# Decoder layer: delta-rule attention, selective state-space scan, mixture of experts

A Trainium2 kernel in raw Bass, and a series of changes to it. Each change is traced through the code, then its result is given.

A Python model named `Plan` places every step on an engine, records PSUM bank turns, and yields one order per engine; each engine's block then plays its list. PSUM banks pass from TensorE to their readers and back through `s_full` and `s_free`, counted per turn. In the state-space part, the sync queue spreads rows into `bc`, Pool forms the inputs in `hst`, ScalarE forms the decays in `dA`, and the Vector engine scans. The Vector engine and Pool then each multiply one half of `hst`, and TensorE sums the states into PSUM. Attention buffers alternate by `x = b % 2`, and expert weights are split, stored to DRAM and fetched again through `w_ring`.

## The inputs

The reference program's inputs, by name, type and shape:

~~~text
x: float32 [4, 256, 256]
ctx_1024: float32 [4, 256, 128]
L0_attn_Wq: float32 [256, 256]
L0_attn_Wk: float32 [256, 256]
L0_attn_Wv: float32 [256, 256]
L0_attn_Wb: float32 [256, 16]
L0_attn_o_norm_weight: float32 [16]
L0_attn_Wo: float32 [256, 256]
L0_xattn_in_proj_w: float32 [256, 128]
L0_xattn_conv_w: float32 [256, 4]
L0_xattn_conv_b: float32 [256]
L0_xattn_x_proj_w: float32 [40, 256]
L0_xattn_dt_proj_w: float32 [256, 8]
L0_xattn_dt_proj_b: float32 [256]
L0_xattn_A_log: float32 [256, 16]
L0_xattn_D: float32 [256]
L0_ffn_shared_w1: float32 [2, 256, 176]
L0_ffn_shared_b1: float32 [2, 176]
L0_ffn_shared_w2: float32 [2, 176, 256]
L0_ffn_shared_b2: float32 [2, 256]
L0_ffn_routed_w1: float32 [16, 256, 176]
L0_ffn_routed_b1: float32 [16, 176]
L0_ffn_routed_w2: float32 [16, 176, 256]
L0_ffn_routed_b2: float32 [16, 256]
L0_ffn_centroids: float32 [16, 256]
L0_ffn_bias: float32 [16]
~~~

## The kernel

This version passes the check below. Parts that the changes do not touch are left out, as marked.

~~~python
from contextlib import ExitStack
import concourse.bass as bass
from concourse import mybir
F32 = mybir.dt.float32
BF16 = mybir.dt.bfloat16
F32R = mybir.dt.float32r
ALU = mybir.AluOpType
ACT = mybir.ActivationFunctionType
AX_X = mybir.AxisListType.X
P = 128
B, L, D = 4, 256, 256
T = B * L
KT = D // P
H, DH = 16, 16
HH = P // DH
C = 16
NC = L // C
W3 = 3 * C
CH = NC // 2
CLO = 2
BL = 2 * L
GB = 2
GT_ = GB * L
NG = B // GB
DM, DS, DC, DR = 128, 16, 4, 8
DI = 2 * DM
LP = L + DC - 1
NE, NSH, KR, DFF = 16, 2, 4, 176
NX = NE + NSH
FT = -(-NX * DFF // P)
FP = FT * P
EPS = 1e-5
LN2 = 0.6931471805599453
SCALE_LOG2 = 20
LN_EXP = "natural_log_exp_and_others"
HT = 2
TP = HT * DH
NT = P // TP
C_ID, C_BLK, C_E, C_MA, C_MP, C_BIAS = 0, 128, 256, 272, 288, 304
C_HM = C_BIAS + 6
C_HN = C_HM + HT
C_HE = C_HN + HT
BI_ONE, BI_EPS, BI_K, BI_Q, BI_TINY, BI_LESS = range(6)
C_ALL = C_HE + HT * C
TILE_K, TILE_KT, TILE_T, TILE_W = range(4)
TILE_U, TILE_S, TILE_G = TILE_K, TILE_KT, TILE_T
NREC = NC - 2
NITER = NG * DS
MID = 2
GATE_PARTS = 8
NT2 = NG * FT
HC = C // 2
PAD = C * C + C
NWS = 2
FREE = NSH * DFF // P
NHC = 5
RING = 8
HOP = 0.15
NBC = 4
BLOCK, FETCH = 256, 3.75
class Plan:
    def __init__(self):
        self.ops, self.turns, self.ins = {}, {}, {}
        self.order = {e: [] for e in ("pe", "act", "dve", "pool", "sp")}
    def op(self, engine, name, which, us, after=(), takes=(), frees=(), lag=0.0, ins=0):
        key = (engine, name, which)
        self.ops[key] = (us, lag, [a for a in after if a], list(takes), list(frees))
        self.ins[key] = ins
        return key
    def play(self, fixed, begin):
        users, way = {k: [] for k in self.ops}, {}
        for k, (_, _, after, _, _) in self.ops.items():
            for a in after:
# ... lines 74 to 91 left out
        def choice(k):
            at = max([done[a] + HOP * (a[0] != k[0]) for a in self.ops[k][2]] + [engine[k[0]]])
            banks = []
            for key in self.ops[k][3]:
                name = key[0]
                if name in fixed:
                    b = fixed[name](key)
                    at = max(at, bank_at[b])
                else:
                    free = [b for b in sorted(ring) if b not in banks]
                    b = min(free, key=lambda b: bank_at[b])
                    at = max(at, bank_at[b])
                banks.append(b)
            return at, banks
        while open_:
            ways = {k: choice(k) for k in open_}
            k = min(open_, key=lambda k: (ways[k][0], -way[k]))
            at, banks = ways[k]
            us, lag, _, takes, frees = self.ops[k]
            open_.remove(k)
            self.order[k[0]].append(k[1:])
            now, left_ins = at + (us if not self.ins[k] else 0.0), self.ins[k]
            while left_ins:
                n = min(left_ins, BLOCK - in_block)
                now += us * n / self.ins[k]
                in_block += n
# ... lines 118 to 127 left out
            for key in frees:
                if key[0] == "bank":
                    ring.add(key[1])
                    bank_at[key[1]] = done[k]
                else:
                    bank_at[self.turns[key][0]] = done[k]
            for n in users[k]:
                left[n] -= 1
                if not left[n]:
                    open_.append(n)
        self.done = done
def attention(op, b, on, wo):
    if b % 2:
        on = [*on, ("act", "tile_u", b - 1)]
    k = op("pe", "k", b, 1.9, on, takes=[("k", b)], ins=16)
    vt = op("dve", "vt", b, .8, [("act", "v", b), *([("pe", "UW1", b - 2)] if b >= 2 else [])])
    beta = op("sp", "beta", b, 2.0, [("sp", "beta_st", 0), *([("dve", "solve2", b - 2)] if b >= 2 else [])], lag=3.0)
    k = op("act", "k", b, .7, [k])
    ssk = op("pe", "ssk", b, 1.2, [k], takes=[("ssk", b)], ins=8)
    r = op("act", "kn", b, 1.5, [ssk, *wo], frees=[("ssk", b)])
    kn = op("dve", "kn", b, .8, [r], frees=[("k", b)])
    q = op("pe", "q", b, 1.9, [ssk], takes=[("q", b)], ins=16)
    q = op("act", "q", b, .7, [q, r])
    ssq = op("pe", "ssq", b, 1.2, [q], takes=[("ssq", b)], ins=8)
    qn = op("act", "qn", b, 1.5, [ssq, kn], frees=[("ssq", b)])
    qn = op("dve", "qn", b, .8, [qn], frees=[("q", b)])
    tile_k = op("act", "tile_k", b, 1.4, [kn])
    p, d, a = tile_k, qn, None
    for w in range(4):
        p = op("pe", f"P{w}", b, 1.5, [p, qn], takes=[(f"P{w}", b)], ins=128)
        d = op("dve", f"P{w}", b, .65, [p, d, beta])
        a = op("act", f"P{w}", b, .95, [d, a], frees=[(f"P{w}", b)])
    s = op("dve", "solve0", b, 7.5, [d])
    s = op("dve", "solve1", b, 6.4, [s])
    s = op("dve", "solve2", b, 1.9, [s, beta])
    tile_t = op("act", "tile_t", b, 1.4, [s])
    uw, w_, u_, gq, h_ = [], [], [], [], []
    for c in range(2):
        uw.append(op("pe", f"UW{c}", b, 1.9, [tile_t, a, vt, *uw], takes=[(f"UW{c}", b)], ins=256))
    for c in range(2):
        w_.append(op("dve", f"UW{c}", b, .9, [uw[c], *w_]))
        u_.append(op("act", f"UW{c}", b, .45, [w_[c], *u_], frees=[(f"UW{c}", b)]))
        p = op("pe", f"GQ{c}", b, 1.5, [w_[c], *gq], takes=[(f"GQ{c}", b)], ins=256)
        gq.append(op("dve", f"GQ{c}", b, 1.4, [p], frees=[(f"GQ{c}", b)]))
        h_.append(op("pe", f"H{c}", b, 1.4, [u_[c], *h_], takes=[(f"H{c}", b)], ins=256 if c == 0 else 224))
    tile_u = op("act", "tile_u", b, 1.4, [u_[1]])
    s = op("act", "H0", b, .25, [h_[0]])
    tile_s, base, o = [], [], []
    for c in range(1, NREC + 1):
        p = op("pe", f"S{c}", b, .4, [s, gq[c // CH], h_[c // CH]], ins=32)
        s = op("act", f"S{c}", b, .25, [p], frees=[(f"H{c // CH}", b)] * (c in (CH - 1, NREC)))
        if c in (CH - 1, NREC):
            tile_s.append(op("act", f"tile_s{c // CH}", b, .85, [s, h_[c // CH]]))
    for c in range(4):
        base.append(op("pe", f"base{c}", b, 1.05, [tile_u, *base], takes=[("O", b)] * (c == 0), ins=128))
    for c in range(2):
        o.append(op("pe", f"O{c}", b, 1.6, [base[3], tile_s[c], gq[1], *o], ins=224 + 32 * c))
    o = op("act", "O1", b, 1.25, [o[1]], frees=[("O", b)])
    ms = op("pe", "ms", b, 1.2, [o], takes=[("ms", b)])
    ms = op("act", "ms", b, 1.4, [ms], frees=[("ms", b)])
    on = op("dve", "on", b, .9, [ms])
    wo = op("pe", "wo", b, 2.0, [on], takes=[("wo", b)], ins=16)
    ln = op("dve", "ln", b, 2.1, [wo], frees=[("wo", b)])
    ln = op("act", "ln", b, .6, [ln])
    return on, wo, op("dve", "lnorm", b, 1.0, [ln])
def work():
# ... lines 194 to 206 left out
    for b in range(B):
        p = op("pe", "v", b, 1.9, [p, xe[-1] if b > 1 else None], takes=[("v", b)], ins=16)
        v.append(op("act", "v", b, .65, [p, silu[0]], frees=[("v", b)]))
    p = op("pe", "b", 0, 3.6, [p], takes=[("b", 0), ("b", 1)], ins=16)
    beta = op("act", "b", 0, 3.8, [p, *v, silu[1]], frees=[("b", 0), ("b", 1)])
    op("sp", "beta_st", 0, .6, [beta], lag=2.6)
    dt = op("pe", "dt_rows", 0, 6.7, silu, takes=[("xdbl", 0), ("xdbl", 1)])
    dtlo = op("act", "dtlo", 0, 1.8, [dt, beta])
    rows = op("dve", "rows", 0, 1.4, [dtlo], frees=[("xdbl", 0), ("xdbl", 1)])
    kept = op("sp", "rows", 0, .3, [rows], lag=2.6)
    zero = op("dve", "zero", 0, .5, [rows])
    pe_, act_, dve_ = dtlo, dtlo, rows
    for et in range(2):
        pe_ = op("pe", "dt", et, 2.0, [pe_, ("act", "tile_k", 0)], takes=[("dt", et, 0), ("dt", et, 1)])
        act_ = op("act", "dt", et, 7.3, [pe_, dve_] if et else [pe_], frees=[("dt", et, 0), ("dt", et, 1)])
        dve_ = op("pool", "dt", et, 10.4, [act_, kept])
    staged = []
    for g in range(FT):
        r = op("sp", "wraw", g, .3, [staged[g - NWS][1] if g >= NWS else None, ("pool", "dbu", g)], lag=3.5)
        h = op("act", "whi", g, .62, [r])
        lo = op("pool", "wlo", g, 1.3, [h])
        staged.append((lo, op("sp", "wst", g, .3, [lo], lag=4.0)))
    on, wo, lnorm = {}, {}, {}
    for b in range(B):
        on[b], wo[b], lnorm[b] = attention(op, b, [on[b - 2]] if b >= 2 else [eye], [wo[b - 2]] if b >= 2 else [])
    decay, add, scan, dbu, sums, y_out = None, {}, {}, {}, {}, []
    padd = {}
    for i in range(NITER):
        th, n = divmod(i, DS)
        bc = op("sp", "bc", i, .3, [kept, dbu.get(i - NBC), add.get(i - NBC), padd.get(i - NBC)], lag=4.5)
        decay = op("act", "decay0", i, .75, [dve_, zero, scan.get(i - 2), decay])
        decay = op("act", "decay1", i, .75, [decay])
        dbu[i] = op("pool", "dbu", i, 2.5, [bc, dve_, sums.get(i - NHC)])
        scan[i] = op("dve", "scan", i, 2.4, [decay, dbu[i]])
        add[i] = op("dve", "add", i, .7, [scan[i], bc])
        padd[i] = op("pool", "padd", i, 1.3, [scan[i], bc])
        sums[i] = op("pe", "sum", i, 2.05, [add[i], padd[i], sums.get(i - 1), *(y_out if n == 0 else [])],
                     takes=[("ysum", th, 0), ("ysum", th, 1)] * (n == 0), ins=8)
        if n == DS - 1:
            y_out = [op("dve", "y_out", th, 1.7, [sums[i], dve_],
                        frees=[("bank", 2), ("bank", 3)] if th == NG - 1 else [("ysum", th, 0), ("ysum", th, 1)])]
            y_done = y_out[0]
            if th == 0:
                y_first = y_done
    chain_end = [on[2], on[3]]
    sel = op("sp", "sel", 0, 1.0, [*chain_end, *[s[1] for s in staged[-NWS:]]], lag=4.0)
    outs, rel, lo_, hid, loads = {}, {}, {}, {}, {}
    normed, seq, out_seq = None, None, None
    mid_done = {}
    for th in range(NG):
        a = op("act", "gate", th, 3.9, [y_first if th == 0 else y_done, lnorm[2 * th], lnorm[2 * th + 1]])
        d = op("dve", "gate", th, 1.7, [a])
        p = op("pe", "yT", th, 2.0, [d], takes=[("yT", th, 0), ("yT", th, 1)])
        d = op("dve", "yT", th, 3.8, [p, normed], frees=[("yT", th, 0), ("yT", th, 1)])
        a = op("act", "yT", th, .6, [d])
        normed = d = op("dve", "ynorm", th, 2.0, [a])
        p = op("pe", "x3T", th, 2.0, [d], takes=[("x3T", th, 0), ("x3T", th, 1)])
        a3 = op("act", "x3T", th, 1.4, [p], frees=[("x3T", th, 0), ("x3T", th, 1)])
# ... lines 265 to 295 left out
PLAN = work()
def decoder_layer(nc, x_tok_d, x_t_d, ctx_t_d, wqkvb_d, onorm_d, wo_d, inproj_d, convw_d, convb_d, xproj_d,
# ... lines 298 to 301 left out
    scr_w = nc.dram_tensor("scr_w", (FT, P, 2, 2 * D), F32).ap()
    scr_x = nc.dram_tensor("scr_x", (2 * DS, T), F32).ap()
    scr_b = nc.dram_tensor("scr_b", (B, HH, BL), F32).ap()
    with ExitStack() as ctx:
        def sb(name, shape, dt=F32):
            return ctx.enter_context(nc.sbuf_tensor(name, shape, dt))
        def sem(name):
            return ctx.enter_context(nc.semaphore(name))
        def sems(name, n=2):
            return [sem(f"{name}{i}") for i in range(n)]
        bank = [ctx.enter_context(nc.psum_tensor(f"bank{i}", [P, 512], F32)) for i in range(8)]
# ... lines 313 to 335 left out
        ln_r = [sb(f"ln_r{g}", [P, 4]) for g in range(3)]
        b1 = sb("b1", [P, FT])
        cent = sb("cent", [P, KT, NE])
        ebias = sb("ebias", [P, NE])
        sig = sb("sig", [P, 4, NE])
        sc = sb("sc", [P, 4, NE])
        rank = sb("rank", [P, 4, NE])
        gsum = sb("gsum", [P, 4])
        g96 = sb("g96", [P, 4, 96])
        lmask = sb("lmask", [P, NE * NE])
        arena_s = sb("arena_s", [P, 2 * B * LP])
        arena_h = sb("arena_h", [P, 2 * NHC * GT_])
        bc = sb("bc", [P, NBC, 2, GT_])
        du = sb("du", [P, 2, T])
        delta = sb("delta", [P, 2, T])
        u = sb("u", [P, 2, T])
        layer = ctx.enter_context(ExitStack())
        def sb_of_layer(name, shape, dt=F32):
            return layer.enter_context(nc.sbuf_tensor(name, shape, dt))
        tiles = [[sb_of_layer(f"tiles{x}_{k}", [P, 2, 2, CH, HT, DH]) for k in range(4)] for x in range(2)]
# ... lines 356 to 366 left out
        b2 = sb_of_layer("b2", [NX, D])
        def w1_tile(i, part, kt):
            return w_ring[:, i % RING, part, P * kt:P * kt + P]
        def w2_tile(i, part):
            return w_ring[:, i % RING, part, D:2 * D]
        ident = const[:, C_ID:C_ID + P]
        blk = const[:, C_BLK:C_BLK + P]
        eye16 = const[:, C_E:C_E + C]
        mask_a = const[:, C_MA:C_MA + C]
        mask_p = const[:, C_MP:C_MP + C]
        head_mask = const[:, C_HM:C_HM + HT]
        head_minus = const[:, C_HN:C_HN + HT]
        head_eye = const[:, C_HE:C_HE + HT * C].rearrange("p (g n) -> p g n", g=HT)
        def bias_col(i):
            return const[:, C_BIAS + i:C_BIAS + i + 1]
        xpad = arena_s[:, 0:2 * B * LP].rearrange("p (e b l) -> p e b l", e=2, b=B)
        ctxT = bc[:, NBC - 1, :, :].rearrange("p k n -> p (k n)")
        dA = arena_s[:, 0:4 * GT_].rearrange("p (k n) -> p k n", k=2)
        sp_z = arena_h[:, 0:T]
        sp_w = arena_h[:, T:2 * T]
        sp_l = arena_h[:, 2 * T:3 * T]
        inproj = arena_h[:, 2 * T:2 * T + DI]
        xproj = arena_h[:, 2 * T + DI:2 * T + DI + 2 * 104].rearrange("p (e n) -> p e n", e=2)
        hst = [arena_h[:, 2 * GT_ * k:2 * GT_ * (k + 1)] for k in range(NHC)]
        rows, dtlo = du[0:2 * DS, 0, :], du[:, 1, :]
        def hcn(t):
            return t.rearrange("p (h c n) -> p h c n", h=2, c=NC)
        def hjn(t):
            return t.rearrange("p (h c n) -> p h c n", h=2, c=CH)
        def hcg(x):
            return tiles[x][TILE_K][:, :, :, :, :, :].rearrange("p a h c g n -> p (a h c) g n").rearrange("p (h c) g n -> p h c g n", h=2)
        def csn(t):
            return t.rearrange("p (c q) -> p c q", c=CLO)[:, :, 0:C * C].rearrange("p c (s n) -> p c s n", s=C)
        def flat(t):
            return t[:, :, :, :].rearrange("p h c n -> p (h c n)")
# ... lines 402 to 489 left out
        LD_SSM, LD_C, LD_ATT, LD_SEL = 8 * 16, 3 * 16, 3 * 16, 2 * 16
        def part(name):
            return slice(CH * int(name[-1]), CH * int(name[-1]) + CH)
        @block.sync
        def _(sp):
            def load(dst, src, s):
                sp.dma_start(dst, src).then_inc(s, 16)
# ... lines 497 to 510 left out
            def read(key):
                b_, n = turns[key]
                sp.wait_ge(s_full[b_], n + 1)
            def keep_beta():
                sp.wait_ge(s_sig, NG)
                for th in range(NG):
                    for half in range(2):
                        sp.dma_start(scr_b[GB * th:GB * th + GB, :, L * half:L * half + L].rearrange("b h l -> h b l"),
                                     at_g[th][HH * half:HH * half + HH, :].rearrange("h (b l) -> h b l", b=GB)).then_inc(s_bst, 16)
# ... lines 520 to 531 left out
            def keep_rows():
                sp.wait_ge(s_rows, NG)
                sp.dma_start(scr_x, rows).then_inc(s_xkept, 16)
            def spread_rows(i):
                th, n = divmod(i, DS)
                if i == 0:
                    sp.wait_ge(s_xkept, 16)
                    sp.wait_ge(s_u, 2)
                if i >= NBC:
                    sp.wait_ge(s_dbu, i - NBC + 1)
                    sp.wait_ge(s_hc, i - NBC + 1)
                    sp.wait_ge(s_hcp, i - NBC + 1)
                sp.dma_start(bc[:, i % NBC, :, :],
                             scr_x.rearrange("(k n) t -> n k t", k=2)[n, :, GT_ * th:GT_ * th + GT_].partition_broadcast(P)).then_inc(s_bc[i % NBC], 16)
            def fetch_raw(g):
                if g >= NWS:
                    sp.wait_ge(s_kept[g % NWS], 16 * (g // NWS))
                sp.dma_start(w_hl[g % NWS][:, 1, :].bitcast(F32), w12_d[g]).then_inc(s_raw[g % NWS], 16)
            def keep(g):
                sp.wait_ge(s_wlo, g + 1)
                sp.dma_start(scr_w[g], w_hl[g % NWS][:, :, :].bitcast(F32)).then_inc(s_kept[g % NWS], 16)
            def fetch(i):
                if i == 0:
                    for s in range(NWS):
                        sp.wait_ge(s_kept[s], 16 * ((FT - 1 - s) // NWS + 1))
                if i < RING:
                    read(("O", B - 2))
                    read(("O", B - 1))
                    for x in range(2):
                        sp.wait_ge(s_on[x], 2)
                else:
                    sp.wait_ge(s_hguse, i - RING + 1)
                sp.dma_start(w_ring[:, i % RING, :, :].bitcast(F32), scr_w[i % FT]).then_inc(s_wld[i % RING], 16)
            def fetch_sel():
                for s in range(NWS):
                    sp.wait_ge(s_kept[s], 16 * ((FT - 1 - s) // NWS + 1))
                for x in range(2):
                    sp.wait_ge(s_on[x], 2)
                load(sel[:, :], sel_d, s_ld_sel)
                load(b2[:, :], b2_d, s_ld_sel)
            def give_out(th):
                for n in range(4 * th, 4 * th + 4):
                    sp.wait_ge(s_last, n + 1)
                    sp.dma_start(out_d[P * n:P * (n + 1), :], xres[:, n, :]).then_inc(s_out, 16)
            for name, which in order["sp"]:
# ... lines 577 to 596 left out
        def _(pool):
# ... lines 598 to 604 left out
            def link(ins):
                chain[0] += 1
                ins.then_inc(s_pool, 1)
                pool.wait_ge(s_pool, chain[0])
            def softplus(et):
# ... lines 610 to 615 left out
                if et == 0:
                    pool.wait_ge(s_xkept, 16)
                pool.tensor_tensor(du[:, et, :], delta[:, et, :], u[:, et, :], ALU.mult).then_inc(s_du, 1)
            def split_lo(g):
                pool.wait_ge(s_whi, g + 1)
                w = w_hl[g % NWS]
                pool.tensor_tensor(w[:, 1, :], w[:, 1, :].bitcast(F32), w[:, 0, :], ALU.subtract).then_inc(s_wlo, 1)
            def inputs(i):
                th = i // DS
                if i == 0:
                    pool.wait_ge(s_du, 2)
                pool.wait_ge(s_bc[i % NBC], 16 * (i // NBC + 1))
                if i >= NHC:
                    last, n = divmod(i - NHC, DS)
                    if n < DS - 1:
                        pool.wait_ge(s_summed, i - NHC + 1 - last)
                    else:
                        for et in range(2):
                            b_, turn = turns[("ysum", last, et)]
                            pool.wait_ge(s_full[b_], turn + 1)
                pool.tensor_tensor(hst[i % NHC].rearrange("p (e t) -> p e t", e=2), du[:, :, GT_ * th:GT_ * th + GT_],
                                   bc[:, i % NBC, 0, :].unsqueeze(1).broadcast_to([P, 2, GT_]), ALU.mult).then_inc(s_dbu, 1)
            def add_states(i):
                pool.wait_ge(s_bc[i % NBC], 16 * (i // NBC + 1))
                pool.wait_ge(s_scan, i + 1)
                h = hst[i % NHC][:, GT_:2 * GT_]
                pool.tensor_tensor(h, h, bc[:, i % NBC, 1, :], ALU.mult).then_inc(s_hcp, 1)
            def hidden_lo(i):
                pool.wait_ge(s_hghi, i + 1)
                pool.tensor_tensor(hg_lo[i % 2][:, :], hrel[:, i % 2, :], hg_hi[i % 2][:, :], ALU.subtract).then_inc(s_hglo, 1)
# ... lines 646 to 657 left out
        def _(pe):
            def fill(key):
                b_, n = turns[key]
                if n:
                    pe.wait_ge(s_free[b_], n)
                return bank[b_]
            def filled(key, mm):
                mm.then_inc(s_full[turns[key][0]], 1)
            def conv_input(i):
                et, th = divmod(i, 2)
                pe.wait_ge(s_ld_ssm, LD_SSM)
                k = ("xe", i)
                filled(k, pe.matmul(fill(k)[:, :], inproj[:, P * et:P * et + P],
                                    ctxT[:, GT_ * th:GT_ * th + GT_], start=True, stop=True))
            def dt_rows():
                pe.wait_ge(s_u, 2)
                for th in range(NG):
                    k = ("xdbl", th)
                    o = fill(k)
                    for et in range(2):
                        mm = pe.matmul(o[0:104, :], xproj[:, et, :], u[:, et, GT_ * th:GT_ * th + GT_],
                                       start=(et == 0), stop=(et == 1))
                    filled(k, mm)
            def betas():
                pe.wait_ge(s_ld_c, LD_C)
                for th in range(NG):
                    k = ("b", th)
                    o = fill(k)
                    for kt in range(KT):
                        mm = pe.matmul(o[0:H, :], wqkvb[:, kt, 3 * D:3 * D + H], xT[:, kt, GT_ * th:GT_ * th + GT_],
                                       start=(kt == 0), stop=(kt == KT - 1))
                    filled(k, mm)
            def dt_all(et):
                pe.wait_ge(s_dtlo, NG)
                for th in range(NG):
                    k = ("dt", et, th)
                    filled(k, pe.matmul(fill(k)[:, :], dtproj[96:96 + DR, P * et:P * et + P],
                                        dtlo[96:96 + DR, GT_ * th:GT_ * th + GT_], start=True, stop=True))
            def sum_states(i):
                th, n = divmod(i, DS)
                pe.wait_ge(s_hc, i + 1)
                pe.wait_ge(s_hcp, i + 1)
                for et in range(2):
                    k = ("ysum", th, et)
                    o = fill(k) if n == 0 else bank[turns[k][0]]
                    mm = pe.matmul(o[:, :], ident, hst[i % NHC][:, GT_ * et:GT_ * et + GT_], start=(n == 0), stop=(n == DS - 1))
                    if n == DS - 1:
                        filled(k, mm)
                if n < DS - 1:
                    mm.then_inc(s_summed, 1)
            def products(o, at, x, k, half, c, moving, start, stop):
                for t in range(NT):
                    r = slice(TP * t, TP * t + TP)
                    w = hcg(x)[r, half, c, :, :] if k == TILE_K else tiles[x][k][r, c // CH, half, c % CH, :, :]
                    mm = pe.matmul(o[r, at], w.rearrange("p g n -> p (g n)"), moving[r],
                                   start=start, stop=stop, skip_group_check=True)
                return mm
# ... lines 715 to 838 left out
            def x3_columns(th):
                for n in range(2):
# ... lines 841 to 847 left out
                    filled(k, mm)
            def gates(th, part):
                if part == 0:
                    if th == 0:
# ... lines 852 to 886 left out
            def out_bank(th, tt):
                return bank[turns[("out", th, tt // 2)][0]][:, D * (tt % 2):D * (tt % 2) + D]
# ... lines 889 to 903 left out
            def output_bias(th):
                for tt in range(4):
                    mm = pe.matmul(out_bank(th, tt), gT[th][0:NX, P * tt:P * tt + P], b2[:, :], start=False, stop=True,
                                   skip_group_check=True)
                    if tt % 2:
                        filled(("out", th, tt // 2), mm)
# ... lines 910 to 935 left out
        def _(act):
            chain = [0]
            def link(ins):
                chain[0] += 1
                ins.then_inc(s_act, 1)
                act.wait_ge(s_act, chain[0])
            def take(key):
                b_, n = turns[key]
                act.wait_ge(s_full[b_], n + 1)
                return bank[b_]
            def free(key):
                act.nop().then_inc(s_free[turns[key][0]], 1)
            def signal(ins, s, count, key):
                ins.then_inc(s, 1)
                act.wait_ge(s, count)
                free(key)
            def conv_rows(i):
                et, th = divmod(i, 2)
                k = ("xe", i)
                o = take(k)
                link(act.activation(xpad[:, et, GB * th:GB * th + GB, DC - 1:LP],
                                    o[:, :].rearrange("p (b l) -> p b l", b=GB), ACT.Copy))
                free(k)
                act.nop().then_inc(s_xpad, 1)
            def betas():
                for th in range(NG):
                    k = ("b", th)
                    signal(act.activation(at_g[th][0:H, :], take(k)[0:H, :], ACT.Sigmoid), s_sig, th + 1, k)
                nc.scalar.preload_act_table_set(LN_EXP)
            def silu(et):
                act.wait_ge(s_conv, et + 1)
                act.activation(u[:, et, :], u[:, et, :], ACT.Silu).then_inc(s_u, 1)
            def dt_rows():
                link(act.activation(negA[:, :, :], alog[:, :, :], ACT.Exp))
                link(act.activation(negA[:, :, :], negA[:, :, :], ACT.Copy, scale=-1.0))
                for th in range(NG):
                    o = take(("xdbl", th))
                    act.activation(dtlo[96:96 + DR, GT_ * th:GT_ * th + GT_], o[96:96 + DR, :], ACT.Copy).then_inc(s_dtlo, 1)
            def softplus(et):
                if et:
# ... lines 976 to 987 left out
            def decays(i, et):
                th, n = divmod(i, DS)
                if i >= 2:
                    act.wait_ge(s_scan, i - 1)
                else:
                    act.wait_ge(s_delta, 2)
# ... lines 994 to 997 left out
            def spread(x, kind, src, done):
                for g in range(HT):
                    act.activation(tiles[x][kind][:, :, :, :, g, :], hcn(src[:, :]).rearrange("p h (a c) n -> p a h c n", a=2), ACT.Copy,
                                   scale=head_mask[:, g:g + 1]).then_inc(done[x], 1)
            def step(name, b):
# ... lines 1003 to 1011 left out
                if name in ("kn", "qn"):
# ... lines 1013 to 1021 left out
                    act.activation(r, r, ACT.Exp, scale=-0.5,
                                   bias=bias_col(BI_Q if name == "qn" else BI_K)).then_inc(s_rs[x], 1)
                if name == "tile_k":
                    act.wait_ge(s_k[x], n + 1)
# ... lines 1026 to 1084 left out
            def rstd(g):
                norms[g] += 1
                act.wait_ge(s_var[g], norms[g])
                link(act.activation(ln_r[g][:, :], ln_mv[g][:, :, 1], ACT.Ln, bias=bias_col(BI_EPS)))
                act.activation(ln_r[g][:, :], ln_r[g][:, :], ACT.Exp, scale=-0.5).then_inc(s_rstd[g], 1)
            def gate(th):
                act.wait_ge(s_yout, 2 * (th + 1))
                for bb in range(GB):
                    b = GB * th + bb
                    act.wait_ge(s_x2[b], 2)
                    act.activation(delta[:, :, L * b:L * b + L], xres[:, 2 * b:2 * b + 2, :], ACT.Silu).then_inc(s_z, 1)
                nc.scalar.preload_act_table_set(LN_EXP)
            def x3_columns(th):
                for n in range(2):
                    k = ("x3T", th, n)
                    o = take(k)[:, :].rearrange("p (k t) -> p k t", k=KT)
                    at = GT_ * th + L * n
                    signal(act.activation(xT[:, :, at:at + L], o, ACT.Copy),
                           s_x3T, 2 * th + n + 1, k)
            def split_x3(th):
                act.activation(x_hl[th][:, 0, :, :], xT[:, :, GT_ * th:GT_ * th + GT_], ACT.Copy).then_inc(s_xhi, 1)
            def gates(th, part):
                if part == 0:
                    if th == 0:
# ... lines 1109 to 1116 left out
            def split_hi(g):
                act.wait_ge(s_raw[g % NWS], 16 * (g // NWS + 1))
                w = w_hl[g % NWS]
                act.activation(w[:, 0, :], w[:, 1, :].bitcast(F32), ACT.Copy).then_inc(s_whi, 1)
            def hidden_relu(i):
                k = ("h", i)
                o = take(k)
                if i >= 2:
                    act.wait_ge(s_hglo, i - 1)
                signal(act.activation(hrel[:, i % 2, :], o[:, :], ACT.Relu, bias=b1[:, i % FT:i % FT + 1]),
                       s_rel, i + 1, k)
# ... lines 1128 to 1157 left out
        def _(dve):
            chain = [0]
            def link(ins):
                chain[0] += 1
                ins.then_inc(s_dve, 1)
                dve.wait_ge(s_dve, chain[0])
            def take(key):
                b_, n = turns[key]
                dve.wait_ge(s_full[b_], n + 1)
                return bank[b_]
            def free(key):
                dve.nop().then_inc(s_free[turns[key][0]], 1)
            def signal(ins, s, count, key):
                ins.then_inc(s, 1)
                dve.wait_ge(s, count)
                free(key)
# ... lines 1174 to 1188 left out
            def norm_apply(g, first, tiles, done):
                dve.wait_ge(s_rstd[g], norms[g])
                for tt in range(tiles):
                    dve.tensor_scalar(xres[:, first + tt, :], xres[:, first + tt, :], ln_mv[g][:, tt, 0:1],
                                      ln_r[g][:, tt:tt + 1], ALU.subtract, ALU.mult).then_inc(done, 1)
            def conv(et):
                dve.wait_ge(s_ld_ssm, LD_SSM)
                dve.wait_ge(s_pad, 1)
# ... lines 1197 to 1205 left out
            def constants():
                dve.wait_ge(s_ld_c, LD_C)
                for x in range(2):
                    dve.tensor_copy(qke[x][:, :, :, 2 * C:W3].rearrange("p h c n -> p (h c) n"),
                                    eye16.unsqueeze(1).broadcast_to([P, 2 * NC, C])).then_inc(s_eye, 1)
            def row_copies():
                for th in range(NG):
                    k = ("xdbl", th)
                    o = take(k)
                    dve.wait_ge(s_dtlo, th + 1)
                    signal(dve.tensor_copy(rows[:, GT_ * th:GT_ * th + GT_], o[0:2 * DS, :]), s_rows, th + 1, k)
            def begin():
                for k in range(2):
                    v = dA[:, k, :].rearrange("p (n l) -> p n l", l=L)[:, :, 0:1]
                    dve.memset(v, 0.0).then_inc(s_dA0, 1)
                dve.wait_ge(s_dA0, 2)
            def scan(i):
                dve.wait_ge(s_dA, 2 * (i + 1))
                dve.wait_ge(s_dbu, i + 1)
                link(dve.tensor_tensor_scan(hst[i % NHC], dA[:, i % 2, :], hst[i % NHC], 0.0, ALU.mult, ALU.add))
                dve.nop().then_inc(s_scan, 1)
            def add_states(i):
                dve.wait_ge(s_bc[i % NBC], 16 * (i // NBC + 1))
                h = hst[i % NHC][:, 0:GT_]
                link(dve.tensor_tensor(h, h, bc[:, i % NBC, 1, :], ALU.mult))
                dve.nop().then_inc(s_hc, 1)
            def y_out(th):
                if th == 0:
                    dve.wait_ge(s_ld_small, 80)
                c_ = slice(GT_ * th, GT_ * th + GT_)
                for et in range(2):
                    k = ("ysum", th, et)
                    o = take(k)
                    signal(dve.scalar_tensor_tensor(out=u[:, et, c_], in0=u[:, et, c_], scalar=dskip[:, et:et + 1],
                                                    in1=o[:, :], op0=ALU.mult, op1=ALU.add), s_yout, 2 * th + et + 1, k)
            def solve(b, stage):
                x, n = b % 2, b // 2
                a_c, t_c = csn(a_own[x][:, :]), csn(tt_s[x][:, :])
                two = [tmp_o[x][:, :].rearrange("p (s t r) -> p s t r", s=HC, t=HC), sq[x][:, :].rearrange("p (s t r) -> p s t r", s=HC, t=HC)]
                def block(t, i, j):
                    return t[:, :, HC * i:HC * i + HC, HC * j:HC * j + HC]
# ... lines 1247 to 1261 left out
                if stage == 1:
                    y = block(a_c, 1, 0)
                    for left, right, to, sign in ((block(a_c, 0, 1), block(t_c, 1, 1), y, False),
                                                  (block(t_c, 0, 0), y, block(t_c, 0, 1), True)):
                        for c in range(CLO):
                            dve.tensor_tensor(two[c], left[:, c, :, :].unsqueeze(2).broadcast_to([P, HC, HC, HC]),
                                              right[:, c, :, :].rearrange("p r t -> p t r").unsqueeze(1).broadcast_to([P, HC, HC, HC]),
                                              ALU.mult).then_inc(s_dve, 1)
                        for c in range(CLO):
                            chain[0] += 1
# ... lines 1272 to 1276 left out
                if stage == 2:
                    dve.wait_ge(s_binst[x], 16 * (HH // 2) * (n + 1))
                    bt = binst[x][:, :].rearrange("p (c j) -> p j c", c=CLO).unsqueeze(3).broadcast_to([P, C, CLO, C])
                    t_j = t_c.rearrange("p c j t -> p j c t")
                    link(dve.tensor_tensor(t_j, t_j, bt, ALU.mult))
                    dve.transpose(at_g[x][:, :].rearrange("p (h c t) -> p t h c", h=2, c=NC),
                                  t_c.rearrange("p g j t -> p t g j")).then_inc(s_turned[x], 1)
            def step(name, b):
                x, n = b % 2, b // 2
                k = (name, b)
                if name == "vt":
                    dve.wait_ge(s_v, v_order.index(b) + 1)
                    dve.transpose(vkp[x][:, :, :, 0:C].rearrange("p h c n -> p c h n"),
                                  v_w[b][:, :].rearrange("p (c h n) -> p c h n", c=NC, h=2)).then_inc(s_vc[x], 1)
                if name in ("kn", "qn"):
                    is_q = name == "qn"
                    k = (name[0], b)
                    o = take(k)
                    dve.wait_ge(s_rs[x], 2 * n + 1 + is_q)
                    if is_q and n == 0:
                        dve.wait_ge(s_eye, 2)
                    at = 0 if is_q else C
# ... lines 1299 to 1302 left out
                if name[0] == "P":
# ... lines 1304 to 1306 left out
                    dve.tensor_tensor(vkp[x][:, half, cs, 2 * C:W3], o[:, :, 0:C],
                                      mask_p.unsqueeze(1).broadcast_to([P, CH, C]), ALU.mult).then_inc(s_dve, 1)
                    chain[0] += 1
                    dve.wait_ge(s_beta[x], 16 * HH * (n + 1))
                    dve.tensor_tensor(hcn(at_g[x][:, :])[:, half, cs, :], o[:, :, C:2 * C],
                                      hcn(beta_kc[x][:, :])[:, half, cs, :], ALU.mult).then_inc(s_at[x], 1)
                if name[:5] == "solve":
                    solve(b, int(name[5]))
                if name[:2] == "UW":
                    o = take(k)[:, :].rearrange("p (m n) -> p m n", m=NC)[:, :, C:2 * C]
                    dve.tensor_tensor(tiles[x][TILE_W][:, int(name[2]), :, :, :, :].rearrange("p h c g n -> p (h c) g n"),
                                      o.unsqueeze(2).broadcast_to([P, NC, HT, C]),
                                      head_mask.unsqueeze(1).unsqueeze(3).broadcast_to([P, NC, HT, C]), ALU.mult).then_inc(s_tile_w[x], 1)
                if name[:2] == "GQ":
                    o = hjn(take(k)[:, :])
                    for g in range(HT):
                        dve.scalar_tensor_tensor(out=tiles[x][TILE_G][:, int(name[2]), :, :, g, :].rearrange("p h c n -> p (h c) n"),
                                                 in0=o[:, :, :, 0:C].rearrange("p h c n -> p (h c) n"), scalar=head_minus[:, g:g + 1],
                                                 in1=head_eye[:, g:g + 1, :].broadcast_to([P, NC, C]),
                                                 op0=ALU.mult, op1=ALU.add).then_inc(s_gq[x], 1)
                    q = qke[x][:, :, part(name), 0:C]
                    signal(dve.tensor_tensor(q, q, o[:, :, :, C:2 * C], ALU.subtract),
                           s_gq[x], (HT + 1) * (2 * n + int(name[2]) + 1), k)
                if name == "on":
# ... lines 1331 to 1336 left out
                    dve.scalar_tensor_tensor(out=v, in0=v, scalar=onorm[:, 0:1], in1=k_uv[x][:, :],
                                             op0=ALU.mult, op1=ALU.mult).then_inc(s_on[x], 1)
                if name == "ln":
                    k = ("wo", b)
# ... lines 1341 to 1344 left out
                if name == "lnorm":
                    norm_apply(x, 2 * b, 2, s_x2[b])
            def gate(th):
                dve.wait_ge(s_yout, 2 * (th + 1))
                for bb in range(GB):
                    b = GB * th + bb
                    dve.wait_ge(s_x2[b], 2)
                    dve.wait_ge(s_z, b + 1)
                    yv = u[:, :, L * b:L * b + L]
                    dve.tensor_tensor(yv, yv, delta[:, :, L * b:L * b + L], ALU.mult).then_inc(s_ys, 1)
            def y_rows(th):
                for n in range(2):
                    k = ("yT", th, n)
                    x = xres[:, 4 * th + 2 * n:4 * th + 2 * n + 2, :]
                    link(dve.tensor_tensor(x, x, take(k)[:, :].rearrange("p (t d) -> p t d", t=2), ALU.add))
                    free(k)
                norm_stats(MID, 4 * th, 4)
            def split_x3(th):
                dve.wait_ge(s_xhi, th + 1)
                dve.tensor_tensor(x_hl[th][:, 1, :, :], xT[:, :, GT_ * th:GT_ * th + GT_], x_hl[th][:, 0, :, :],
                                  ALU.subtract).then_inc(s_xlo, 1)
            def gates(th, part):
                rk0, rk1 = rk
                ge = rk0.rearrange("p (t e j) -> p t e j", t=4, e=NE)
# ... lines 1369 to 1424 left out
            def add_experts(th):
                for tt in range(4):
                    k = ("out", th, tt // 2)
                    o = take(k)[:, D * (tt % 2):D * (tt % 2) + D]
                    link(dve.scalar_tensor_tensor(out=xres[:, 4 * th + tt, :], in0=xres[:, 4 * th + tt, :], scalar=2.0,
                                                  in1=o, op0=ALU.mult, op1=ALU.add))
                    if tt % 2:
                        free(k)
            for name, which in order["dve"]:
                if name == "conv":
                    conv(which)
                elif name == "wb":
                    constants()
                elif name == "rows":
                    row_copies()
                elif name == "zero":
                    begin()
                elif name == "scan":
                    scan(which)
                elif name == "add":
                    add_states(which)
                elif name == "y_out":
                    y_out(which)
                elif name == "gate":
                    gate(which)
                elif name == "yT":
                    y_rows(which)
                elif name == "ynorm":
# ... lines 1453 to 1467 left out
_OUTS = [((4, 256, 256), "float32")]
def kernel(**inputs):
# ... lines 1470 to 1478 left out
    def side_by_side(shared, routed):
        return np.concatenate([shared, routed], axis=0)
# ... lines 1481 to 1510 left out
    lmask = np.tile((np.arange(NE)[None, :] < np.arange(NE)[:, None]).reshape(1, -1), (P, 1)).astype(np.float32)
    sel = (np.arange(96)[:, None] % 32 == np.arange(FP)[None, :] // DFF).astype(ml_dtypes.bfloat16)
    arrays = {
# ... lines 1514 to 1517 left out
        "onorm": np.tile(v["L0_attn_o_norm_weight"], HH).reshape(P, 1),
# ... lines 1519 to 1538 left out
    args = [nc.dram_tensor(k, a.shape, mybir.dt.from_np(a.dtype), kind="ExternalInput").ap() for k, a in arrays.items()]
    out = nc.dram_tensor("out_0", (T, D), F32, kind="ExternalOutput").ap()
# ... lines 1541 to 1544 left out
~~~

## The check

Each version is built for the chip and then run in the instruction-level simulator with its race detector on. The run must end, and the outputs must be finite and agree with the reference within bounds. A version can fail by a data race (a PSUM bank conflict among them), a semaphore race, a deadlock, NaN or inf, wrong values, a read of memory that it has not written, or a refusal by the build. The simulator fills memory that was never written with NaN and refuses most reads of bytes that still belong to an earlier tile.

## Change 1, to the kernel above

~~~diff
--- before.py
+++ after.py
@@ -696,7 +696,6 @@
             def sum_states(i):
                 th, n = divmod(i, DS)
                 pe.wait_ge(s_hc, i + 1)
-                pe.wait_ge(s_hcp, i + 1)
                 for et in range(2):
                     k = ("ysum", th, et)
                     o = fill(k) if n == 0 else bank[turns[k][0]]
@@ -1219,15 +1218,28 @@
                     v = dA[:, k, :].rearrange("p (n l) -> p n l", l=L)[:, :, 0:1]
                     dve.memset(v, 0.0).then_inc(s_dA0, 1)
                 dve.wait_ge(s_dA0, 2)
+            def inputs(i):
+                th = i // DS
+                if i == 0:
+                    dve.wait_ge(s_du, 2)
+                dve.wait_ge(s_bc[i % NBC], 16 * (i // NBC + 1))
+                if i >= NHC:
+                    last, n = divmod(i - NHC, DS)
+                    if n < DS - 1:
+                        dve.wait_ge(s_summed, i - NHC + 1 - last)
+                    else:
+                        for et in range(2):
+                            take(("ysum", last, et))
+                link(dve.tensor_tensor(hst[i % NHC].rearrange("p (e t) -> p e t", e=2), du[:, :, GT_ * th:GT_ * th + GT_],
+                                       bc[:, i % NBC, 0, :].unsqueeze(1).broadcast_to([P, 2, GT_]), ALU.mult))
             def scan(i):
                 dve.wait_ge(s_dA, 2 * (i + 1))
-                dve.wait_ge(s_dbu, i + 1)
-                link(dve.tensor_tensor_scan(hst[i % NHC], dA[:, i % 2, :], hst[i % NHC], 0.0, ALU.mult, ALU.add))
+                h = hst[i % NHC]
+                link(dve.tensor_tensor_scan(h, dA[:, i % 2, :], h, 0.0, ALU.mult, ALU.add))
                 dve.nop().then_inc(s_scan, 1)
             def add_states(i):
-                dve.wait_ge(s_bc[i % NBC], 16 * (i // NBC + 1))
-                h = hst[i % NHC][:, 0:GT_]
-                link(dve.tensor_tensor(h, h, bc[:, i % NBC, 1, :], ALU.mult))
+                h = hst[i % NHC].rearrange("p (e t) -> p e t", e=2)
+                link(dve.tensor_tensor(h, h, bc[:, i % NBC, 1, :].unsqueeze(1).broadcast_to([P, 2, GT_]), ALU.mult))
                 dve.nop().then_inc(s_hc, 1)
             def y_out(th):
                 if th == 0:
~~~

The change defines `inputs` in the Vector engine's block, makes that engine's `add_states` multiply both halves of `hst`, and removes the waits on `s_dbu` in `scan` and `s_hcp` in `sum_states`. Two things are to be checked: whether every write of `hst[i % NHC]` by `inputs` is complete before `scan` reads it, and whether each half of `hst` is multiplied by `bc` exactly once before `sum_states`.

The plan still holds `dbu[i] = op("pool", "dbu", i, 2.5, ...)`, and `self.order[k[0]].append(k[1:])` files a step under its own engine. `order["dve"]` therefore has no `dbu` step, and the new `inputs` is called by nothing. Pool's `inputs` remains the writer of `hst[i % NHC]` and still raises `s_dbu`. Before its instruction, `scan(i)` now awaits only `s_dA`, the semaphore of ScalarE's decays. For i = 0 those decays wait on `s_delta`, which announces `delta`, a factor of `du`; Pool's product needs `s_du` and `s_bc[0]` and comes after `du`. The Trainium skill's architecture overview says engines run in parallel and synchronize only through semaphores. So `scan(0)` reads and overwrites 1024 columns of `arena_h` with nothing ordering it after Pool's write.

The second half is also wrong. Pool's `add_states` still multiplies `hst[i % NHC][:, GT_:2 * GT_]`, and the Vector engine's now covers both halves, so that half takes the factor twice, and `sum_states` awaits `s_hc` without `s_hcp`. This fault lies after the scan, so the unordered read in `scan` is met first.

Verdict: it fails with a data race.

Result: the version failed with a data race.

~~~text
RaceCondition: Single-core race (core 0)
READ(arena_h) without proper synchronization with prior op WRITE(arena_h) which is Pool instruction #20, but this READ is only synchronized with Pool instructions through #18.
Prior Instruction I-522 :  PL TensorTensor wait:S[s_bc0]>=16 out=[dt.float32@arena_h_set:[[5120, 128], [1, 1024]]] in=[dt.float32@du_set:[[2048, 128], [1024, 2], [1, 512]], dt.float32@bc_set:[[4096, 128], [0, 2], [1, 512]]] op=AluOpType.mult  update:S[s_dbu]++1
[cut]
~~~

## Change 2, to the kernel above

~~~diff
--- before.py
+++ after.py
@@ -1286,6 +1286,8 @@
                 k = (name, b)
                 if name == "vt":
                     dve.wait_ge(s_v, v_order.index(b) + 1)
+                    if n:
+                        take(("UW1", b - 2))
                     dve.transpose(vkp[x][:, :, :, 0:C].rearrange("p h c n -> p c h n"),
                                   v_w[b][:, :].rearrange("p (c h n) -> p c h n", c=NC, h=2)).then_inc(s_vc[x], 1)
                 if name in ("kn", "qn"):
@@ -1439,6 +1441,8 @@
                     row_copies()
                 elif name == "zero":
                     begin()
+                elif name == "dbu":
+                    inputs(which)
                 elif name == "scan":
                     scan(which)
                 elif name == "add":
~~~

The change makes the Vector engine wait for the `UW1` bank of batch `b - 2` before the `vt` transpose into `vkp[x]`, and adds a `dbu` branch calling `inputs` to its dispatch loop. Two things are to be checked: whether TensorE can fill `UW1` without anything queued behind `vt`, and whether `inputs` is defined in that block wherever `order["dve"]` reaches the `dbu` branch.

`step` sets `x, n = b % 2, b // 2`, so the new wait exists for b = 2 and 3 and names `("UW1", 0)` and `("UW1", 1)`. It asks for the same `s_full` value that the Vector engine's own `UW1` step awaits through `take(k)`. In the plan, `vt` lists `("pe", "UW1", b - 2)`, and `play` opens such a step only when `left[n]` reaches zero. `UW1` of batch b - 2 is thus placed before `vt`, and so are its predecessors: `P0` to `P3`, the solve stages, `tile_t` and `vt` of b - 2. Everything ahead of it in TensorE's queue was placed earlier still, and a freed bank carries the `done[k]` of a step already placed. The fill needs nothing queued behind `vt`.

`dbu` is planned as `op("pool", "dbu", ...)`, so `order["dve"]` never holds that name. `inputs` is a local of Pool's function and is not defined in the Vector engine's block, but Python looks a name up only when its branch runs. The branch is never entered; the change amounts to the extra wait, which is always met.

Verdict: it passes the check.

Result: the version passed the check.

## Change 3, to the kernel above

~~~diff
--- before.py
+++ after.py
@@ -53,11 +53,26 @@
 PAD = C * C + C
 NWS = 2
 FREE = NSH * DFF // P
-NHC = 5
+NHC = 4
 RING = 8
 HOP = 0.15
-NBC = 4
+NBC = 5
 BLOCK, FETCH = 256, 3.75
+BEGIN = {1: ("act", "kn"), 2: ("pe", "UW1"), 3: ("dve", "solve2"), "dt": ("dve", "P3"), "scan": ("dve", "qn")}
+AHEAD = {("attention", 0): -10, ("attention", 1): -10, ("attention", 3): 230, ("experts", 0): 40, ("experts", 1): -160, ("middle", 0): 240, ("middle", 1): 50, ("ssm", 0): 10}
+SSM = ("decay0", "decay1", "dbu", "scan", "add", "padd", "sum", "bc")
+MIDDLE = ("gate", "yT", "ynorm", "x3T", "split", *(f"gates{part}" for part in range(GATE_PARTS)))
+EXPERTS = ("hid", "relu", "mul", "lo", "out", "wload")
+OTHER = ("xe", "conv", "silu", "wb", "b", "beta_st", "dt_rows", "dtlo", "rows", "zero", "dt", "wraw", "whi", "wlo", "wst", "y_out", "sel",
+         "b2", "fin", "nst", "nap", "outs")
+def stage(name, i):
+    if name in SSM:
+        return "ssm", i // DS
+    if name in MIDDLE:
+        return "middle", i
+    if name in EXPERTS:
+        return "experts", i // FT
+    return ("else", 0) if name in OTHER else ("attention", i)
 class Plan:
     def __init__(self):
         self.ops, self.turns, self.ins = {}, {}, {}
~~~

The change sets `NHC` to 4 and `NBC` to 5, and defines `BEGIN`, `AHEAD`, name groups and a function `stage`. Two things are to be checked: whether the smaller `arena_h` still holds its other views and each `hst` slot is reused only after `sum_states` has read it, and whether the `bc` slots, the `s_bc` semaphores and `ctxT` in `bc[:, NBC - 1, :, :]` agree with five slots.

`arena_h` is `[P, 2 * NHC * GT_]`, now 4096 columns. `sp_l` ends at 3072, `xproj` at 2048 + 256 + 208 = 2512, and four `hst` slots of 1024 end at 4096. From i = 4, Pool's `inputs(i)` awaits `sum_states(i - 4)`. `s_summed` rises on 15 of every 16 steps, so `i - NHC + 1 - last` is its count after that step; for the sixteenth, both `ysum` turns are awaited. The increment sits on the second matmul, and the Trainium skill's TensorE page says matmuls complete in program order. The plan's `sums.get(i - NHC)` follows the same constant.

`bc` grows by the 1024 columns that `arena_h` gives up. Slot, semaphore index and count all come from `NBC`: `bc[:, i % NBC, :, :]`, `s_bc[i % NBC]`, `16 * (i // NBC + 1)`. From i = 5 a load awaits `s_dbu`, `s_hc` and `s_hcp` at i - 4, covering the slot's three readers. `ctxT` takes slot 4, whose 1024 columns equal `T`. Load 4 stands behind `keep_rows`, whose `s_rows` wait follows `xdbl` and hence `u`, built from the `conv_input` products. No printed line uses `BEGIN`, `AHEAD` or the new function `stage`; the `stage` in `solve` is its own parameter.

Verdict: it passes the check.

Result: the version passed the check.
